# A change to a kernel

A Trainium2 kernel in raw Bass. Each change is traced through the code before it is run; then its result is given, and at the end why.

## The inputs

From the reference program:

~~~python
kernel_name = 'mk_gnn_preln_d1_gnn_r8_fece94'
_drawn_inputs = setup_inputs
def setup_inputs(seed: int=0):
    np.random.seed(seed)
    _w = jnp.asarray
    def _rec_inputs():
        import jax
        import jax.numpy as jnp
        _gk = jax.random.key(seed)
        x = -6.415e-05 + 1 * jax.random.normal(jax.random.fold_in(_gk, 1), (1250, 1024), jnp.float32)
        _s = jax.random.randint(jax.random.fold_in(_gk, 2), (20000,), 0, 1250, jnp.int32)
        _d = jax.random.randint(jax.random.fold_in(_gk, 3), (20000,), 0, 1250, jnp.int32)
        _loop = jnp.arange(1250, dtype=jnp.int32)
        src = jnp.concatenate([_s, _d, _loop])
        dst = jnp.concatenate([_d, _s, _loop])
        _o = jnp.argsort(dst, stable=True)
        src = src[_o]
        dst = dst[_o]
        return (x, src, dst)
    x, src, dst = _rec_inputs()
    def _L0_gnn_setup():
        import jax, jax.numpy as jnp
        import numpy as np
        N_NODES = 1250
        N_EDGES = 10000
        D = 1024
        def _sage_sum(h, src, dst, Ws, Wn, b):
            h_neigh = jax.ops.segment_sum(h[src], dst, num_segments=N_NODES)
            return h @ Ws + h_neigh @ Wn + b
        key = jax.random.key(seed)
        ks = jax.random.split(key, 8)
        s = 1.0 / np.sqrt(D)
        x = jax.random.normal(ks[0], (N_NODES, D), dtype=jnp.float32)
        edge_index = jax.random.randint(ks[1], (2, N_EDGES), 0, N_NODES, dtype=jnp.int32)
        Ws1 = jax.random.normal(ks[2], (D, D), dtype=jnp.float32) * s
        Wn1 = jax.random.normal(ks[3], (D, D), dtype=jnp.float32) * s
        b1 = jnp.zeros((D,), dtype=jnp.float32)
        Ws2 = jax.random.normal(ks[4], (D, D), dtype=jnp.float32) * s
        Wn2 = jax.random.normal(ks[5], (D, D), dtype=jnp.float32) * s
        b2 = jnp.zeros((D,), dtype=jnp.float32)
        return {'x': x, 'edge_index': edge_index, 'Ws1': Ws1, 'Wn1': Wn1, 'b1': b1, 'Ws2': Ws2, 'Wn2': Wn2, 'b2': b2}
    _L0_gnn_all = _L0_gnn_setup()
    _L0_gnn_in = {k: v for k, v in _L0_gnn_all.items() if k in ('Ws1', 'Wn1', 'b1', 'Ws2', 'Wn2', 'b2')}
    del _L0_gnn_all
    return {'x': x, 'src': src, 'dst': dst, 'L0_gnn_Ws1': _L0_gnn_in['Ws1'], 'L0_gnn_Wn1': _L0_gnn_in['Wn1'], 'L0_gnn_b1': _L0_gnn_in['b1'], 'L0_gnn_Ws2': _L0_gnn_in['Ws2'], 'L0_gnn_Wn2': _L0_gnn_in['Wn2'], 'L0_gnn_b2': _L0_gnn_in['b2']}
def setup_inputs(seed=0):
    import zlib
    import numpy as np
    out = dict(_drawn_inputs(seed))
    spreads = {'L0_gnn_b1': (0.0, 0.8), 'L0_gnn_b2': (0.0, 0.8)}
    factors = {}
    for name, (base, spread) in spreads.items():
        noise = np.random.default_rng([zlib.crc32(name.encode()), seed]).standard_normal(out[name].shape)
        drawn = base * np.exp(spread * noise) if base else spread * noise
        out[name] = jnp.asarray(drawn.astype(out[name].dtype))
    for name, factor in factors.items():
        out[name] = (out[name] * factor).astype(out[name].dtype)
    return out
~~~

## The kernel

This version passes the check below. Parts that the changes do not touch are left out, as marked.

~~~python
import concourse.bass as bass
from concourse import mybir
from contextlib import ExitStack
F32 = mybir.dt.float32
F32R = mybir.dt.float32r
F16 = mybir.dt.float16
I32 = mybir.dt.int32
ALU = mybir.AluOpType
ACT = mybir.ActivationFunctionType
P = 128
N = 1250
D = 1024
E = 41250
KF = D // P
NT = -(-N // P)
LAST = N - (NT - 1) * P
NPAD = NT * P
HALF = D // 2
# ... lines 19 to 88 stand in the diff
        base = up(nc.sbuf_base)
        def at(name, shape, dt, offset):
            return nc.alloc_sbuf_tensor_at(name, shape, dt, offset=base + offset)
        def sem(name):
            return ctx.enter_context(nc.semaphore(name))
        AT0 = 2 * KF * N * 4
        R0 = AT0 + NT * NPAD * 4
        W0 = R0 + 2 * HALF * 4 * NT
        HT = at("HT", [P, 2, KF, N], F32R, 0)
        AT = at("AT", [P, NT, NPAD], F32R, AT0)
        xin = at("xin", [P, NT, D], F32, AT0)
        hbuf = at("hbuf", [P, 2, D], F32, AT0 + NT * D * 4)
# ... lines 101 to 123 stand in the diff
        W_st_raw = at("W_st_raw", [P, 2, KF, P], F32, ST0)
        y_st = at("y_st", [P, 2, NT, P], F32R, ST0 + 2 * D * 4)
# ... lines 126 to 128 left out
        b2_sb = at("b2_sb", [P, HALF], F32, W0 + KF * 2 * HALF * 4 + 2 * HALF * 4)
        o = max(C0, ST0 + 2 * D * 4 + 2 * NPAD * 4)
# ... lines 131 to 173 stand in the diff
        tile_done = sem("tile_done"); y2_hi = sem("y2_hi"); tile_freed = sem("tile_freed")
        x2_in = [sem(f"x2_in_{i}") for i in range(2)]; x2_biased = sem("x2_biased")
# ... lines 176 to 183 stand in the diff
        def _(sp):
# ... lines 185 to 198 left out
            sp.dma_start(edge_ints[:, 0, :], src.rearrange("(p e) -> p e", p=EP)).then_inc(edges_in, 16)
            sp.dma_start(edge_ints[:, 1, :], dst.rearrange("(p e) -> p e", p=EP)).then_inc(edges_in, 16)
            for t in range(1, 5):
                load_x_tile(t)
                if t < 4:
                    load_w(wn1, 0, 2 * (t - 1))
# ... lines 205 to 211 stand in the diff
            load_w(wn1, 0, 7)
            for t in range(5, NT):
                load_x_tile(t)
            with nc.allow_non_contiguous_dma("4 KB bias as a column for each feature tile"):
                sp.dma_start(b1_sb[:, :], b1.rearrange("(k p) -> p k", p=P)).then_inc(consts_in, 16)
# ... lines 217 to 226 stand in the diff
                (half, t), r = divmod(i, NT), rows_of(i % NT)
# ... lines 228 to 236 left out
            for what, n in sync_order():
                if what == "slab":
                    slab_used(0, n)
                    load_w(wn1, 1, n)
# ... lines 241 to 266 stand in the diff
                    load_w_st(j)
# ... lines 268 to 287 left out
            for half in range(2):
# ... lines 289 to 309 left out
                sp.dma_start(out[(NT - 1) * P:N, half * HALF:(half + 1) * HALF],
                             x_out[:LAST, (NT - 1) % 2, :]).then_inc(out_saved[(NT - 1) % 2], 16)
# ... lines 312 to 314 left out
        def _(pool):
            nc.gpsimd.memset(minus_half[:, :], -0.5).then_inc(pool_self, 1)
# ... lines 317 to 324 stand in the diff
            nc.gpsimd.memset(ident[:, :], 0.0).then_inc(pool_self, 1)
# ... lines 326 to 331 stand in the diff
                nc.gpsimd.tensor_tensor(W[:, k, LO, :], W_raw[:, k, LO, :], W[:, k, HI, :].bitcast(F32),
                                        ALU.subtract).then_inc(w_lo, 1)
# ... lines 334 to 337 left out
            for t in range(NT):
# ... lines 339 to 346 left out
                pool.wait_ge(norm_self, 2 * t + 2)
# ... lines 348 to 363 stand in the diff
                pool.wait_ge(b2_in, 16 * (half + 1))
# ... lines 365 to 370 left out
        def _(act):
# ... lines 372 to 402 left out
            for i in range(2, EARLY):
                save_y1(i)
# ... lines 405 to 455 stand in the diff
            def y_st_high(j):
                act.wait_ge(yst_in, 32 * j + 32)
                nc.scalar.activation(y_st[:, HI, 0:NT - 1, :], y_st_raw[:, LO, 0:NT - 1, :], ACT.Copy).then_inc(yst_hi, 1)
                nc.scalar.activation(y_st[:LAST, HI, NT - 1, :], y_st_raw[:LAST, LO, NT - 1, :], ACT.Copy).then_inc(yst_hi, 1)
            def h1_save(j, parity):
                act.wait_ge(h1_done, j + 1)
                for c, (o_, w_) in enumerate(CH):
                    nc.scalar.activation(h1T[:, bass.ds(j, 1), o_:o_ + w_], PS[:, CHBANK[parity][c], 0:w_].unsqueeze(1),
# ... lines 464 to 470 stand in the diff
                    h1_save(2 * q + parity, parity)
# ... lines 472 to 501 left out
        def _(dve):
            count = [0]
            def chain(ins):
                ins.then_inc(dve_self, 1)
                count[0] += 1
                dve.wait_ge(dve_self, count[0])
# ... lines 508 to 515 left out
            def low_of_h(t):
                r, b = rows_of(t), 2 * (t % 2)
                dve.wait_ge(ht_hi, t + 1)
                nc.vector.tensor_tensor(
                    HT[:, LO, :, t * P:t * P + r],
                    PSF[:, b * 512:b * 512 + D].rearrange("p (k c) -> p k c", k=KF)[:, :, 0:r],
# ... lines 522 to 541 stand in the diff
                    low_of_h(t - 2)
                if t == 2:
                    sample_edges()
                if t == 3:
                    dve.wait_ge(counted, 1)
                    chain(nc.vector.tensor_scalar(row_f[:, :], PS[0:1, 5, 0:NW], float(SAMPLE), float(-SAMPLE), ALU.mult, ALU.add))
                    chain(nc.vector.tensor_scalar(row_f[:, :], row_f[:, :], 0.0, None, ALU.max))
# ... lines 549 to 596 stand in the diff
                                        ALU.subtract).then_inc(w_lo, 1)
            with dve.Fori(0, KF) as j:
                dve.wait_ge(wst_hi, j + 1)
                nc.vector.tensor_tensor(W_st[:, LO, :, :], W_st_raw[:, LO, :, :], W_st[:, HI, :, :].bitcast(F32),
                                        ALU.subtract).then_inc(wst_lo, 1)
# ... lines 602 to 620 left out
            for half in range(2):
# ... lines 622 to 629 left out
                for t in range(NT):
# ... lines 631 to 637 left out
                    nc.vector.tensor_tensor(x_out[:r, i, :], PS[:r, RING34[n % 4], :], x_out[:r, i, :],
# ... lines 639 to 650 stand in the diff
                    ins = nc.tensor.matmul(PS[:r, bank, :], HT[:, a, k, t * P:t * P + r], W[:, k, b, :],
                                           start=first and m == 0, stop=last and m == 2)
                return ins
            def y1_products(i, k, first, last):
# ... lines 655 to 660 left out
                ins = slab_products(bank, t, k, first, last)
                if last:
# ... lines 663 to 669 stand in the diff
                pe.wait_ge(h_ready, t + 1)
                if t >= 2:
                    pe.wait_ge(ht_lo, t - 1)
                for k in range(KF):
                    c = 2 * (t % 2) * 512 + k * P
                    last = nc.tensor.transpose(PSF[:, c:c + r], hbuf[:r, t % 2, k * P:(k + 1) * P], ident[:r, :r])
# ... lines 676 to 682 stand in the diff
                y1_products(i, k, k == 0, k == KF - 1)
            pe.wait_ge(ht_lo, NT)
            for what, *rest in stage1_order():
                n, step = (rest + [None])[0], rest[1:]
                if what == "y1":
                    i, k = n, step[0]
                    if i == 2 * NT - 1:
# ... lines 690 to 744 stand in the diff
                pe.wait_ge(wst_lo, j + 1)
                for k in range(KF):
                    for m, (a, b) in enumerate(PRODUCTS):
                        for c, (o_, w_) in enumerate(CH):
                            ins = nc.tensor.matmul(PS[:, banks[c], 0:w_], W_st[:, a, k, :], HT[:, b, k, o_:o_ + w_],
# ... lines 750 to 756 stand in the diff
                        for c, (o_, w_) in enumerate(CH):
                            ins = nc.tensor.matmul(PS[:, banks[c], 0:w_], y_st[:r, part, s, :].bitcast(dt),
                                                   AT[:r, s, o_:o_ + w_].bitcast(dt),
                                                   start=False, stop=s == NT - 1 and part == LO)
                ins.then_inc(h1_done, 1)
            def layer_two(half, dt):
# ... lines 763 to 774 left out
                for t in range(NT):
# ... lines 776 to 785 left out
                    for s in range(NT):
                        r = rows_of(s)
                        for part in (HI, LO):
                            ins = nc.tensor.matmul(PS[:rows_of(t), bank, :], AT[:r, s, t * P:t * P + rows_of(t)].bitcast(dt),
                                                   y2[:r, s, part, :].bitcast(dt),
# ... lines 791 to 797 stand in the diff
                    with pe.Fori(0, 2) as half:
                        layer_two(half, dt)
def kernel(x, src, dst, L0_gnn_Ws1, L0_gnn_Wn1, L0_gnn_b1, L0_gnn_Ws2, L0_gnn_Wn2, L0_gnn_b2):
# ... lines 801 to 805 left out
    for name, a in (("x", x), ("src", src), ("dst", dst), ("ws1", L0_gnn_Ws1), ("wn1", L0_gnn_Wn1), ("b1", L0_gnn_b1),
# ... lines 807 to 809 left out
        args.append(nc.dram_tensor(name + "_in", a.shape, mybir.dt.from_np(a.dtype), kind="ExternalInput").ap())
    args.append(nc.dram_tensor("out_0", (N, D), F32, kind="ExternalOutput").ap())
# ... lines 812 to 814 left out
~~~

## The check

Each version is built for the chip and then run in the instruction-level simulator with its race detector on. The run must end, and the outputs must be finite and agree with the reference within bounds. A version can fail by a data race, a semaphore race, a deadlock, NaN or inf, wrong values, a read of memory that it has not written, or a refusal by the build. The simulator fills memory that was never written with NaN and refuses most reads of bytes that still belong to an earlier tile.

## Change 1, to the kernel above

~~~diff
--- before.py
+++ after.py
@@ -19,70 +19,68 @@
 HI, LO = 0, 1
 PRODUCTS = ((HI, HI), (HI, LO), (LO, HI))
 CH = ((0, 418), (418, 416), (834, 416))
-WIN = 32
+WIN = 16
 NW = NPAD // WIN
 WPT = P // WIN
-ROW = 10
+ROW = 5
 EROWS = E // ROW
 SAMPLE = 3
 EP = 125
 EPP = E // EP
 RPP = EPP // ROW
 NSAMP = RPP // SAMPLE
-SLOTS = 8
-ACT_STEPS = (1, 5, 9)
+KEY = WIN + 2
+ANY = 8
+NCOL = NT * WIN
+GROUP = 3
+NG = -(-NW // GROUP)
+HOT = 4
 SLAB_LAG = 6
 EPS = 1e-5
-EXACT = 4096
 EARLY = 5
+LEAD, SPAN = 2, 110
 def up(size):
     return -(-size // 32) * 32
 def rows_of(t):
     return LAST if t == NT - 1 else P
+def group_of(w):
+    return w // GROUP
+def last_of_group(w):
+    return w % GROUP == GROUP - 1 or w == NW - 1
 def stage1_order():
-    order = []
-    for g in range(NT // 2):
-        tiles = [i for i in range(EARLY + 3 * g, EARLY + 3 * g + 3) if i < 2 * NT - 1]
-        units = [("y1", i, k) for i in tiles for k in range(KF)]
-        for n in (2 * g, 2 * g + 1):
-            mine = units[len(units) * (n % 2) // 2:len(units) * (n % 2 + 1) // 2]
-            for c in range(ROW + 1):
-                order += mine[len(mine) * c // (ROW + 1):len(mine) * (c + 1) // (ROW + 1)]
-                if c < ROW:
-                    order.append(("count", n, c))
-            if n < NT - 1:
-                order.append(("turn", n))
-    last = [("y1", 2 * NT - 1, k) for k in (5, 6, 7, 0, 1, 2, 3, 4)]
-    return order + last[:3] + [("turn", NT - 1)] + last[3:6] + [("check",)] + last[6:]
-def stage1_ends(*kinds):
+    slabs = [("y1", i, k) for i in range(EARLY, 2 * NT - 1) for k in range(KF)]
+    slabs += [("y1", 2 * NT - 1, k) for k in (5, 6, 7, 0, 1, 2, 3, 4)]
+    order, w = [], 0
+    for n, slab in enumerate(slabs):
+        order.append(slab)
+        while w < NW and LEAD + w * SPAN // NW <= n:
+            order.append(("count", w))
+            w += 1
+    return order[:-2] + [("check",)] + order[-2:]
+def y1_ends():
     events = stage1_order()
-    for p, event in enumerate(events):
-        y1_ends = event[0] == "y1" and event[1] not in [e[1] for e in events[p + 1:] if e[0] == "y1"]
-        if event[0] in kinds and (y1_ends or event[0] == "turn" or event[0] == "count" and event[2] == ROW - 1):
-            yield p, event[:2]
+    return {max(p for p, e in enumerate(events) if e[:2] == ("y1", i)): i for i in range(EARLY, 2 * NT)}
 def sync_order():
-    ends = dict(stage1_ends("y1", "turn"))
+    ends = y1_ends()
     for p, event in enumerate(stage1_order()):
         if event[:2] == ("y1", NT - 1):
             yield ("slab", event[2])
-        if event == ("turn", NT - 1):
+        if event == ("y1", 2 * NT - 1, 7):
             yield ("w_st", 0)
         if p in ends:
-            yield ends[p]
+            yield ("y1", ends[p])
 def scalar_order():
-    ends = dict(stage1_ends("y1", "count", "turn"))
+    ends = y1_ends()
     slabs = [p for p, event in enumerate(stage1_order()) if event[:2] == ("y1", NT - 1)]
     for p, event in enumerate(stage1_order()):
         if p in ends:
-            yield ends[p]
-        if event[0] == "count" and event[2] % 2:
-            n, i = divmod(event[1] * ROW + event[2] + 2, ROW)
-            if n < NT and i in ACT_STEPS:
-                yield ("onehot", n, i)
+            yield ("y1", ends[p])
+        if event[0] == "count" and last_of_group(event[1]):
+            yield ("count", group_of(event[1]))
         if p - SLAB_LAG in slabs:
             yield ("slab", slabs.index(p - SLAB_LAG))
 def gnn_kernel(nc, x, src, dst, ws1, wn1, b1, ws2, wn2, b2, out):
-    edge_rows = nc.dram_tensor("edge_rows", (EROWS + P + 3, 2 * ROW), F32, kind="Internal").ap()
+    edge_rows = nc.dram_tensor("edge_rows", (EROWS + P + 3, 3 * ROW), F32, kind="Internal").ap()
     y1_dram = nc.dram_tensor("y1_dram", (N, D), F32, kind="Internal").ap()
     ctx = ExitStack()
     with ctx:
@@ -101,23 +99,33 @@
         W = at("W", [P, KF, 2, HALF], F32R, W0)
         W_raw = at("W_raw", [P, KF, 2, HALF], F32, W0)
         o = R0
-        onehot_src = at("onehot_src", [P, SLOTS, N], F16, o); o += up(SLOTS * N * 2)
-        iota_f16 = at("iota_f16", [P, N], F16, o); o += up(N * 2)
-        DST0 = o
-        onehot_dst = at("onehot_dst", [P, WPT * ROW, WIN], F16, o); o += up(WPT * ROW * WIN * 2)
-        window_edges = at("window_edges", [P, NW, 2 * ROW], F32, o); o += up(NW * 2 * ROW * 4)
-        A_rows = at("A_rows", [P, N], F32, o); o += up(N * 4)
-        A_cols = at("A_cols", [P, NT, P], F32, o); o += up(NT * P * 4)
+        hot_m = at("hot_m", [P, HOT, ROW, P], F16, o); o += up(HOT * ROW * P * 2)
+        hot_n = at("hot_n", [P, HOT, ROW, NCOL], F16, o); o += up(HOT * ROW * NCOL * 2)
+        iota_m = at("iota_m", [P, P], F16, o); o += up(P * 2)
+        iota_n = at("iota_n", [P, NCOL], F16, o); o += up(NCOL * 2)
+        window_edges = at("window_edges", [P, NW, 3, ROW], F32, o); o += up(NW * 3 * ROW * 4)
+        win_start = at("win_start", [P, NW], F32, o); o += up(NW * 4)
+        row_f = at("row_f", [1, NW], F32, o); o += up(NW * 4)
+        row_i = at("row_i", [1, NW], I32, o); o += up(NW * 4)
         ident = at("ident", [P, P], F32, o); o += up(P * 4)
+        edges = at("edges", [EP, RPP, 3, ROW], F32, o); o += up(EPP * 3 * 4)
+        EDGE0 = o
+        edge_ints = at("edge_ints", [EP, 2, EPP], I32, o); o += up(2 * EPP * 4)
+        src_parts = at("src_parts", [EP, 2, EPP], I32, o); o += up(2 * EPP * 4)
+        samples = at("samples", [EP, NSAMP, NW], F16, o); o += up(NSAMP * NW * 2)
+        pad_row = at("pad_row", [P, 3 * ROW], F32, o); o += up(3 * ROW * 4)
+        assert o <= W0, o - W0
+        o = EDGE0
+        any_m = at("any_m", [P, 2, P], F16, o); o += up(2 * P * 2)
+        any_n = at("any_n", [P, 2, NT * P], F16, o); o += up(2 * NT * P * 2)
+        any_iota = at("any_iota", [P, NT, P], F16, o); o += up(NT * P * 2)
+        any_key = at("any_key", [EP, RPP, ROW], F32, o); o += up(EPP * 4)
+        zeros = at("zeros", [P, P], F16, o); o += up(P * 2)
+        any_cols = at("any_cols", [P, NT, P], F32, o); o += up(NT * P * 4)
         assert o <= W0, o - W0
         o = W0 + KF * 2 * HALF * 4
         y1_out = at("y1_out", [P, 2, HALF], F32, o); o += up(2 * HALF * 4)
-        onehot_dst_odd = at("onehot_dst_odd", [P, WPT * ROW, WIN], F16, o)
-        edges = at("edges", [EP, RPP, 2, ROW], F32, o); o += up(EPP * 2 * 4)
-        ONEHOT_DST = (onehot_dst, onehot_dst_odd)
         C0 = o
-        edge_ints = at("edge_ints", [EP, 2, EPP], I32, R0)
-        pad_row = at("pad_row", [P, 2 * ROW], F32, R0 + up(2 * EPP * 4))
         h1T = at("h1T", [P, KF, N], F32, R0)
         ST0 = W0 + 5 * 2 * HALF * 4
         W_st = at("W_st", [P, 2, KF, P], F32R, ST0)
@@ -131,43 +139,33 @@
         b1_sb = at("b1_sb", [P, KF], F32, o); o += up(KF * 4)
         stats = at("stats", [P, 2, 2, 6], F32, o); o += up(2 * 2 * 6 * 4)
         mv = at("mv", [P, 2, 2], F32, o); o += 32
-        iota32 = at("iota32", [P, WIN], F32, o); o += up(WIN * 4)
-        degree = at("degree", [P, NT], F32, o); o += 64
-        check = at("check", [P, 2], F32, o); o += 32
+        degree = at("degree", [P, NG], F32, o); o += up(NG * 4)
+        check = at("check", [P, 1], F32, o); o += 32
         ones = at("ones", [P, 1], F32, o); o += 32
+        ones_f16 = at("ones_f16", [P, 1], F16, o); o += 32
         norm = at("norm", [P, 2, 2], F32, o); o += 32
         unused = at("unused", [P, 8], F32, o); o += 32
         minus_half = at("minus_half", [P, 1], F32, o); o += 32
-        flags_f = at("flags_f", [P, 4], F32, o); o += 32
-        flags = at("flags", [1, 2], I32, o); o += 32
-        early = AT0 + (NT + 2) * D * 4
-        samples = at("samples", [EP, NW], F32, early)
-        row_f = at("row_f", [1, NW], F32, early + NW * 4)
-        row_i = at("row_i", [1, NW], I32, early + 2 * NW * 4)
-        win_start = at("win_start", [P, NW], F32, early + 3 * NW * 4)
-        any_dst = at("any_dst", [P, 2, P], F16, DST0)
-        zeros = at("zeros", [P, P], F16, DST0 + 2 * P * 2)
+        flag_f = at("flag_f", [P, 1], F32, o); o += 32
+        flag = at("flag", [1, 1], I32, o); o += 32
         assert base + o <= nc.sbuf_usable_end, (base + o, nc.sbuf_usable_end)
         PS = ctx.enter_context(nc.psum_tensor("PS", [P, 8, 512], F32))
         PSF = PS[:, :, :].rearrange("p b n -> p (b n)")
         edges_in = sem("edges_in"); consts_in = sem("consts_in"); b2_in = sem("b2_in")
         x_in_t = [sem(f"x_in_{t}") for t in range(NT)]
         setup = sem("setup"); pool_self = sem("pool_self"); dve_self = sem("dve_self"); act_self = sem("act_self")
-        edges_cast = sem("edges_cast"); rows_saved = sem("rows_saved"); edges_back = sem("edges_back")
+        src_split = sem("src_split"); edges_cast = sem("edges_cast"); rows_saved = sem("rows_saved")
         sampled = sem("sampled"); counted = sem("counted"); row_found = sem("row_found")
         windows_in = [sem(f"windows_in_{a}") for a in range(NT)]
-        rebased = sem("rebased")
+        clipped = sem("clipped"); rebased = sem("rebased")
         var_ready = sem("var_ready"); norm_self = sem("norm_self"); norm_ready = sem("norm_ready")
         h_ready = sem("h_ready"); h_turned = sem("h_turned"); ht_hi = sem("ht_hi"); ht_lo = sem("ht_lo")
         w_raw = [sem(f"w_raw_{k}") for k in range(KF)]
         w_hi = sem("w_hi"); w_lo = sem("w_lo"); w_used = sem("w_used")
-        dst_ready = sem("dst_ready"); src_ready = sem("src_ready"); act_src_ready = sem("act_src_ready")
-        src_free = sem("src_free"); counts_saved = sem("counts_saved")
-        turned = sem("turned"); cols_ready = sem("cols_ready"); at_written = sem("at_written")
+        iotas = sem("iotas"); hot_ready = sem("hot_ready"); hot_free = sem("hot_free"); counts_saved = sem("counts_saved")
         y1_done = sem("y1_done"); y1_freed = sem("y1_freed"); y1_saved = [sem(f"y1_saved_{i}") for i in range(2)]
-        check_ready = sem("check_ready"); check_summed = sem("check_summed"); flags_ready = sem("flags_ready")
-        g_ready = sem("g_ready"); g_free = sem("g_free"); g_counts = sem("g_counts"); g_saved = sem("g_saved")
-        g_turned = sem("g_turned"); g_cols = sem("g_cols"); g_written = sem("g_written"); g_self = sem("g_self")
+        check_ready = sem("check_ready"); check_summed = sem("check_summed"); flag_ready = sem("flag_ready")
+        g_self = sem("g_self"); g_ready = sem("g_ready"); g_free = sem("g_free"); g_counts = sem("g_counts"); g_saved = sem("g_saved"); g_written = sem("g_written")
         wst_in = sem("wst_in"); wst_hi = sem("wst_hi"); wst_lo = sem("wst_lo"); wst_used = sem("wst_used")
         yst_in = sem("yst_in"); yst_hi = sem("yst_hi"); yst_lo = sem("yst_lo")
         h1_done = sem("h1_done"); h1_freed = sem("h1_freed"); h1_hi = sem("h1_hi"); h1_lo = sem("h1_lo")
@@ -176,8 +174,8 @@
         out_saved = [sem(f"out_saved_{i}") for i in range(2)]
         RING34 = (6, 7, 0, 1)
         BR1, Y1_BANKS = 6, 2
-        TURN = 3 * 512
-        ACH = ((0, 512), (512, 512), (1024, N - 1024))
+        COUNT_BANKS = (4, 5)
+        ACH = ((0, 4), (4, 4), (8, 2))
         CHBANK = ((0, 1, 2), (3, 4, 5))
         block = ctx.enter_context(nc.Block())
         @block.sync
@@ -205,7 +203,7 @@
                     load_w(wn1, 0, 2 * (t - 1) + 1)
             sp.wait_ge(setup, 1)
             sp.dma_start(edge_rows[EROWS:EROWS + P, :], pad_row[:, :]).then_inc(rows_saved, 16)
-            sp.wait_ge(edges_cast, 2)
+            sp.wait_ge(edges_cast, 3)
             sp.dma_start(edge_rows[0:EROWS, :].rearrange("(p r) c -> p (r c)", p=EP),
                          edges[:, :, :, :].rearrange("p r a c -> p (r a c)")).then_inc(rows_saved, 16)
             load_w(wn1, 0, 6)
@@ -217,10 +215,11 @@
             sp.wait_ge(rows_saved, 32)
             sp.wait_ge(row_found, 1)
             def load_windows(a):
-                with sp.Fori(a * WPT, (a + 1) * WPT) as w:
-                    r = sp.value_load(row_i[0:1, bass.ds(w, 1)], min_val=0, max_val=EROWS)
-                    sp.dma_start(window_edges[:, bass.ds(w, 1), :],
-                                 edge_rows[bass.ds(r, P), :].unsqueeze(1)).then_inc(windows_in[a], 16)
+                _, rows = nc.values_load_multi_w_load_instructions(
+                    row_i[0:1, a * WPT:(a + 1) * WPT], engines=(mybir.EngineType.SP,), min_val=0, max_val=EROWS)
+                for j in range(WPT):
+                    sp.dma_start(window_edges[:, a * WPT + j, :, :].rearrange("p f e -> p (f e)"),
+                                 edge_rows[bass.ds(rows[j], P), :]).then_inc(windows_in[a], 16)
             for a in range(2):
                 load_windows(a)
             def save_y1(i):
@@ -241,26 +240,17 @@
                 elif what == "w_st":
                     sp.wait_ge(w_used, KF - 1 + 3)
                     load_w_st(0)
-                elif what == "turn":
-                    sp.wait_ge(cols_ready, 2 * (n + 1) + 1)
-                    sp.dma_start(AT[:, 0:NT - 1, n * P:(n + 1) * P].bitcast(F32), A_cols[:, 0:NT - 1, :]).then_inc(at_written, 16)
-                    sp.dma_start(AT[:LAST, NT - 1, n * P:(n + 1) * P].bitcast(F32), A_cols[:LAST, NT - 1, :]).then_inc(at_written, 16)
                 else:
                     save_y1(n)
                     if n + 2 < NT:
                         load_windows(n + 2)
-            sp.wait_ge(flags_ready, 1)
-            redo = sp.value_load(flags[0:1, 0:1], min_val=0, max_val=1)
+            sp.wait_ge(flag_ready, 1)
+            redo = sp.value_load(flag[0:1, 0:1], min_val=0, max_val=1)
             with sp.If(redo != 0):
-                sp.dma_start(edges[:, :, :, :].rearrange("p r a c -> p (r a c)"),
-                             edge_rows[0:EROWS, :].rearrange("(p r) c -> p (r c)", p=EP)).then_inc(edges_back, 16)
-                sp.wait_ge(at_written, NT * 32)
-                for t in range(NT):
-                    sp.wait_ge(g_cols, 2 * t + 3)
-                    sp.dma_start(AT[:, 0:NT - 1, t * P:(t + 1) * P].bitcast(F32), A_cols[:, 0:NT - 1, :]).then_inc(g_written, 16)
-                    sp.dma_start(AT[:LAST, NT - 1, t * P:(t + 1) * P].bitcast(F32), A_cols[:LAST, NT - 1, :]).then_inc(g_written, 16)
-                    sp.wait_ge(g_written, 32 * t + 32)
-                sp.wait_ge(g_self, NT)
+                sp.wait_ge(counts_saved, NG)
+                for t in range(NT):
+                    sp.wait_ge(g_saved, t + 1)
+                    sp.dma_start(AT[:, :, t * P:(t + 1) * P].bitcast(F32), any_cols[:, :, :]).then_inc(g_written, 16)
             for j in range(KF):
                 if j:
                     sp.wait_ge(wst_used, j)
@@ -317,8 +307,7 @@
             nc.gpsimd.memset(pad_row[:, :], -1.0).then_inc(setup, 1)
             nc.gpsimd.iota(win_start[:, :], pattern=[[WIN, NW]], base=0, channel_multiplier=0,
                            allow_small_or_imprecise_dtypes=True).then_inc(setup, 1)
-            nc.gpsimd.memset(unused[:, 0:1], 0.0).then_inc(cols_ready, 1)
-            nc.gpsimd.memset(unused[:, 1:2], 0.0).then_inc(g_cols, 1)
+            nc.gpsimd.memset(unused[:, 0:1], 0.0).then_inc(hot_free, HOT)
             nc.gpsimd.memset(unused[:, 2:3], 0.0).then_inc(y1_freed, Y1_BANKS)
             nc.gpsimd.memset(unused[:, 3:4], 0.0).then_inc(h1_freed, 3 + 1)
             nc.gpsimd.memset(unused[:, 4:5], 0.0).then_inc(tile_freed, 4)
@@ -326,6 +315,7 @@
             pool.wait_ge(pool_self, 2)
             nc.gpsimd.affine_select(out=ident[:, :], in_=ident[:, :], compare_op=ALU.not_equal, fill=1.0,
                                     base=0, pattern=[[-1, P]], channel_multiplier=1).then_inc(setup, 1)
+            nc.gpsimd.memset(ones_f16[:, :], 1.0).then_inc(setup, 1)
             nc.gpsimd.memset(ones[:, :], 1.0).then_inc(setup, 1)
             def w_low(n, k):
                 pool.wait_ge(w_hi, n + 1)
@@ -348,16 +338,20 @@
                 nc.gpsimd.tensor_tensor(norm[:r, t % 2, 0:1], m[:, 0:1], norm[:r, t % 2, 1:2], ALU.mult).then_inc(norm_ready, 1)
                 w_low_pair(t - 1)
                 if t == 1:
-                    nc.gpsimd.iota(iota32[:, :], pattern=[[1, WIN]], base=0, channel_multiplier=0,
-                                   allow_small_or_imprecise_dtypes=True).then_inc(pool_self, 1)
-                    nc.gpsimd.iota(iota_f16[:, :], pattern=[[1, N]], base=0, channel_multiplier=0,
-                                   allow_small_or_imprecise_dtypes=True).then_inc(src_free, SLOTS)
+                    nc.gpsimd.iota(iota_m[:, :], pattern=[[1, P]], base=0, channel_multiplier=0,
+                                   allow_small_or_imprecise_dtypes=True).then_inc(iotas, 1)
+                    nc.gpsimd.iota(iota_n[:, :], pattern=[[KEY, NT], [1, WIN]], base=0, channel_multiplier=0,
+                                   allow_small_or_imprecise_dtypes=True).then_inc(iotas, 1)
             for a in range(NT):
                 pool.wait_ge(windows_in[a], WPT * 16)
-                tile_edges = window_edges[:, a * WPT:(a + 1) * WPT, ROW:]
-                nc.gpsimd.tensor_tensor(tile_edges, tile_edges,
-                                        win_start[:, a * WPT:(a + 1) * WPT].unsqueeze(2).to_broadcast([P, WPT, ROW]),
-                                        ALU.subtract).then_inc(rebased, 1)
+                src_tile = window_edges[:, a * WPT:(a + 1) * WPT, 1, :]
+                place = window_edges[:, a * WPT:(a + 1) * WPT, 2, :]
+                nc.gpsimd.tensor_tensor(place, place, win_start[:, a * WPT:(a + 1) * WPT].unsqueeze(2).to_broadcast([P, WPT, ROW]),
+                                        ALU.subtract).then_inc(clipped, 1)
+                pool.wait_ge(clipped, 2 * a + 1)
+                nc.gpsimd.tensor_scalar(place, place, -1.0, float(WIN), ALU.max, ALU.min).then_inc(clipped, 1)
+                pool.wait_ge(clipped, 2 * a + 2)
+                nc.gpsimd.tensor_tensor(src_tile, src_tile, place, ALU.add).then_inc(rebased, 1)
             for k in range(KF):
                 w_low(KF + k, k)
             for half in range(2):
@@ -405,51 +399,31 @@
             def w_st_high(j):
                 act.wait_ge(wst_in, 16 * j + 16)
                 nc.scalar.activation(W_st[:, HI, :, :], W_st_raw[:, LO, :, :], ACT.Copy).then_inc(wst_hi, 1)
-            def onehot(n, i):
-                slot = onehot_src[:, SLOTS - 1, :]
-                act.wait_ge(rebased, n + 1)
-                act.wait_ge(src_free, n * WPT * ROW + (i + 1) * WPT)
-                nc.scalar.activation(slot, iota_f16[:, :], ACT.Abs, scale=-1.0,
-                                     bias=window_edges[:, (n + 1) * WPT - 1, i:i + 1]).then_inc(act_self, 1)
-                act.wait_ge(act_self, n * len(ACT_STEPS) + ACT_STEPS.index(i) + 1)
-                nc.scalar.activation(slot, slot, ACT.Relu, scale=-1.0, bias=1.0).then_inc(act_src_ready, 1)
-            onehot(0, 1)
-            for what, n, *step in scalar_order():
+            def save_counts(g):
+                n = min(GROUP, NW - g * GROUP)
+                act.wait_ge(hot_free, HOT + g * GROUP + n)
+                nc.scalar.activation(
+                    AT[:, :, g * GROUP * WIN:(g * GROUP + n) * WIN].rearrange("p c (w d) -> p c w d", w=n),
+                    PS[:, COUNT_BANKS[g % 2], 0:n * NCOL].rearrange("p (w c d) -> p c w d", w=n, c=NT),
+                    ACT.Copy, accum_out=degree[:, g:g + 1]).then_inc(counts_saved, 1)
+            for what, n in scalar_order():
                 if what == "slab":
                     w_high(KF + n, n)
-                elif what == "onehot":
-                    onehot(n, step[0])
                 elif what == "count":
-                    act.wait_ge(src_free, SLOTS + (n + 1) * WPT * ROW)
-                    if n:
-                        act.wait_ge(turned, n)
-                    nc.scalar.activation(A_rows[:, :], PSF[:, 0:N], ACT.Copy,
-                                         accum_out=degree[:, n:n + 1]).then_inc(counts_saved, 1)
-                elif what == "turn":
-                    act.wait_ge(turned, n + 1)
-                    if n:
-                        act.wait_ge(at_written, 32 * n)
-                    nc.scalar.activation(A_cols[:, 0:NT - 1, :],
-                                         PSF[:, TURN:TURN + (NT - 1) * P].rearrange("p (s c) -> p s c", s=NT - 1), ACT.Copy).then_inc(cols_ready, 1)
-                    nc.scalar.activation(A_cols[:LAST, NT - 1, :], PSF[:LAST, TURN + (NT - 1) * P:TURN + NT * P], ACT.Copy).then_inc(cols_ready, 1)
+                    save_counts(n)
                 else:
                     if n == 2 * NT - 1:
                         w_st_high(0)
                     save_y1(n)
-            act.wait_ge(flags_ready, 1)
-            redo = act.value_load(flags[0:1, 0:1], min_val=0, max_val=1)
+            act.wait_ge(flag_ready, 1)
+            redo = act.value_load(flag[0:1, 0:1], min_val=0, max_val=1)
             with act.If(redo != 0):
-                act.wait_ge(at_written, 32 * NT)
                 for t in range(NT):
                     act.wait_ge(g_counts, t + 1)
-                    nc.scalar.activation(A_rows[:, :], PSF[:, 0:N], ACT.Copy).then_inc(g_saved, 1)
-                    act.wait_ge(g_turned, t + 1)
                     if t:
-                        act.wait_ge(g_written, 32 * t)
-                    nc.scalar.activation(A_cols[:, 0:NT - 1, :],
-                                         PSF[:, TURN:TURN + (NT - 1) * P].rearrange("p (s c) -> p s c", s=NT - 1), ACT.Copy).then_inc(g_cols, 1)
-                    nc.scalar.activation(A_cols[:LAST, NT - 1, :], PSF[:LAST, TURN + (NT - 1) * P:TURN + NT * P], ACT.Copy).then_inc(g_cols, 1)
-                act.wait_ge(g_written, 32 * NT)
+                        act.wait_ge(g_written, 16 * t)
+                    nc.scalar.activation(any_cols[:, :, :], PSF[:, 0:NT * P].rearrange("p (c d) -> p c d", c=NT),
+                                         ACT.Copy).then_inc(g_saved, 1)
             def stationary_high(j):
                 w_st_high(j)
                 y_st_high(j)
@@ -464,7 +438,6 @@
                                          ACT.Identity, bias=b1_sb[:, bass.ds(j, 1)]).then_inc(h1_freed, 1)
             act.wait_ge(consts_in, 16)
             y_st_high(0)
-            act.wait_ge(at_written, 32 * NT)
             with act.Fori(0, KF // 2 - 1) as q:
                 for parity in range(2):
                     stationary_high(2 * q + parity + 1)
@@ -522,20 +495,20 @@
                     HT[:, HI, :, t * P:t * P + r].bitcast(F32), ALU.subtract).then_inc(ht_lo, 1)
             def sample_edges():
                 dve.wait_ge(edges_in, 32)
-                for a in range(2):
-                    nc.vector.tensor_copy(edges[:, :, a, :], edge_ints[:, a, :].rearrange("p (r c) -> p r c", c=ROW)).then_inc(edges_cast, 1)
-                dve.wait_ge(edges_cast, 2)
+                nc.vector.tensor_scalar(src_parts[:, 0, :], edge_ints[:, 0, :], P - 1, None, ALU.bitwise_and).then_inc(src_split, 1)
+                nc.vector.tensor_scalar(src_parts[:, 1, :], edge_ints[:, 0, :], P.bit_length() - 1, None,
+                                        ALU.logical_shift_right).then_inc(src_split, 1)
+                nc.vector.tensor_copy(edges[:, :, 2, :], edge_ints[:, 1, :].rearrange("p (r c) -> p r c", c=ROW)).then_inc(edges_cast, 1)
+                dve.wait_ge(src_split, 1)
+                nc.vector.tensor_copy(edges[:, :, 0, :], src_parts[:, 0, :].rearrange("p (r c) -> p r c", c=ROW)).then_inc(edges_cast, 1)
+                dve.wait_ge(src_split, 2)
+                nc.vector.tensor_scalar(edges[:, :, 1, :], src_parts[:, 1, :].rearrange("p (r c) -> p r c", c=ROW), float(KEY), None,
+                                        ALU.mult).then_inc(edges_cast, 1)
+                dve.wait_ge(edges_cast, 1)
                 dve.wait_ge(setup, 2)
-                for q in range(NSAMP):
-                    s = edges[:, SAMPLE * q, 1, 0:1]
-                    if q == 0:
-                        chain(nc.vector.tensor_scalar(samples[:, :], win_start[:EP, :], s, None, ALU.is_gt))
-                    else:
-                        ins = nc.vector.scalar_tensor_tensor(samples[:, :], win_start[:EP, :], s, samples[:, :], ALU.is_gt, ALU.add)
-                        if q < NSAMP - 1:
-                            chain(ins)
-                        else:
-                            ins.then_inc(sampled, 1)
+                first = edges[:, :, 2, 0:1].rearrange("p (q s) o -> p q (s o)", s=SAMPLE)[:, :, 0:1]
+                nc.vector.tensor_tensor(samples[:, :, :], win_start[:EP, :].unsqueeze(1).to_broadcast([EP, NSAMP, NW]),
+                                        first.to_broadcast([EP, NSAMP, NW]), ALU.is_gt).then_inc(sampled, 1)
             for t in range(NT):
                 statistics(t)
                 if t >= 2:
@@ -549,48 +522,46 @@
                     nc.vector.tensor_copy(row_i[:, :], row_f[:, :]).then_inc(row_found, 1)
             low_of_h(NT - 2)
             low_of_h(NT - 1)
-            dve.wait_ge(pool_self, 3)
-            with dve.Fori(0, NT // 2) as pair:
-                for odd in range(2):
-                    a = pair * 2 + odd
-                    dve.wait_ge(rebased, a + 1)
-                    nc.vector.tensor_tensor(
-                        ONEHOT_DST[odd][:, :, :].rearrange("p (w i) m -> p w i m", w=WPT),
-                        window_edges[:, bass.ds(a * WPT, WPT), ROW:].unsqueeze(3).to_broadcast([P, WPT, ROW, WIN]),
-                        iota32[:, :].unsqueeze(1).unsqueeze(1).to_broadcast([P, WPT, ROW, WIN]),
-                        ALU.is_equal).then_inc(dst_ready, 1)
-                    for i in range(ROW):
-                        for j in range(WPT - (i in ACT_STEPS)):
-                            q = i * WPT + j
-                            dve.wait_ge(src_free, pair * (2 * WPT * ROW) + (odd * WPT * ROW + q + 1))
-                            nc.vector.tensor_scalar(onehot_src[:, q % SLOTS, :], iota_f16[:, :],
-                                                    window_edges[:, bass.ds(a * WPT + j, 1), i], None,
-                                                    ALU.is_equal).then_inc(src_ready, 1)
-            dve.wait_ge(counts_saved, NT)
-            nc.vector.reduce_sum(check[:, 0:1], degree[:, :], axis=mybir.AxisListType.X)
-            chain(nc.vector.reduce_max(check[:, 1:2], degree[:, :], axis=mybir.AxisListType.X))
-            nc.vector.tensor_scalar(check[:, 1:2], check[:, 1:2], float(EXACT), None, ALU.is_gt).then_inc(check_ready, 1)
+            dve.wait_ge(iotas, 2)
+            for w in range(NW):
+                if w % WPT == 0:
+                    dve.wait_ge(rebased, w // WPT + 1)
+                dve.wait_ge(hot_free, w + 1)
+                for i in range(ROW):
+                    nc.vector.tensor_scalar(hot_m[:, w % HOT, i, :], iota_m[:, :], window_edges[:, w, 0, i:i + 1], None,
+                                            ALU.is_equal)
+                    hot = nc.vector.tensor_scalar(hot_n[:, w % HOT, i, :], iota_n[:, :], window_edges[:, w, 1, i:i + 1], None,
+                                                  ALU.is_equal)
+                hot.then_inc(hot_ready, 1)
+            dve.wait_ge(counts_saved, NG)
+            nc.vector.reduce_sum(check[:, 0:1], degree[:, :], axis=mybir.AxisListType.X).then_inc(check_ready, 1)
             dve.wait_ge(check_summed, 1)
-            nc.vector.tensor_scalar(flags_f[0:1, 0:1], PS[0:1, 0, 0:1], float(E), None, ALU.not_equal)
-            chain(nc.vector.tensor_scalar(flags_f[0:1, 1:2], PS[0:1, 0, 1:2], 0.0, None, ALU.is_gt))
-            chain(nc.vector.tensor_tensor(flags_f[0:1, 1:2], flags_f[0:1, 0:1], flags_f[0:1, 1:2], ALU.max))
-            nc.vector.tensor_copy(flags[0:1, :], flags_f[0:1, 0:2]).then_inc(flags_ready, 1)
-            dve.wait_ge(flags_ready, 1)
-            redo = dve.value_load(flags[0:1, 0:1], min_val=0, max_val=1)
+            chain(nc.vector.tensor_scalar(flag_f[0:1, 0:1], PS[0:1, 0, 0:1], float(E), None, ALU.not_equal))
+            nc.vector.tensor_copy(flag[0:1, 0:1], flag_f[0:1, 0:1]).then_inc(flag_ready, 1)
+            dve.wait_ge(flag_ready, 1)
+            redo = dve.value_load(flag[0:1, 0:1], min_val=0, max_val=1)
             with dve.If(redo != 0):
+                for c in range(NT):
+                    nc.vector.tensor_scalar(any_iota[:, c, :], iota_m[:, :], float(c * ANY * KEY), None, ALU.add).then_inc(g_self, 1)
                 nc.vector.memset(zeros[:, :], 0.0).then_inc(g_free, 2)
-                dve.wait_ge(edges_back, 16)
-                with dve.Fori(0, NT) as t:
+                dve.wait_ge(g_self, NT)
+                for t in range(NT):
+                    if t:
+                        dve.wait_ge(g_ready, t * EPP)
+                    nc.vector.tensor_scalar(any_key[:, :, :], edges[:, :, 2, :], float(-t * P), -1.0, ALU.add, ALU.max).then_inc(g_self, 1)
+                    dve.wait_ge(g_self, NT + 3 * t + 1)
+                    nc.vector.tensor_scalar(any_key[:, :, :], any_key[:, :, :], float(P), None, ALU.min).then_inc(g_self, 1)
+                    dve.wait_ge(g_self, NT + 3 * t + 2)
+                    nc.vector.scalar_tensor_tensor(any_key[:, :, :], edges[:, :, 1, :], float(ANY), any_key[:, :, :],
+                                                   ALU.mult, ALU.add).then_inc(g_self, 1)
+                    dve.wait_ge(g_self, NT + 3 * t + 3)
                     with dve.Fori(0, RPP) as r:
                         for q in range(ROW):
-                            dve.wait_ge(g_free, t * EPP + r * ROW + (q + 1))
-                            nc.vector.tensor_scalar(onehot_src[:EP, q % 2, :], iota_f16[:EP, :],
+                            dve.wait_ge(g_free, r * ROW + (t * EPP + q + 1))
+                            nc.vector.tensor_scalar(any_m[:EP, q % 2, :], iota_m[:EP, :],
                                                     edges[:, bass.ds(r, 1), 0, q], None, ALU.is_equal)
-                            nc.vector.tensor_scalar(any_dst[:EP, q % 2, :], iota_f16[:EP, 0:P],
-                                                    edges[:, bass.ds(r, 1), 1, q], None, ALU.is_equal).then_inc(g_ready, 1)
-                    dve.wait_ge(g_ready, t * EPP + EPP)
-                    nc.vector.tensor_scalar(edges[:, :, 1, :], edges[:, :, 1, :], float(P), None, ALU.subtract).then_inc(g_self, 1)
-                    dve.wait_ge(g_self, t + 1)
+                            nc.vector.tensor_scalar(any_n[:EP, q % 2, :], any_iota[:EP, :, :].rearrange("p c d -> p (c d)"),
+                                                    any_key[:, bass.ds(r, 1), q], None, ALU.is_equal).then_inc(g_ready, 1)
             def w_low(n, k):
                 dve.wait_ge(w_hi, n + 1)
                 nc.vector.tensor_tensor(W[:, k, LO, :], W_raw[:, k, LO, :], W[:, k, HI, :].bitcast(F32),
@@ -639,12 +610,15 @@
                                             ALU.add).then_inc(tile_freed, 1)
         @block.tensor
         def _(pe):
-            def turn_counts(saved, saved_n, done):
-                pe.wait_ge(saved, saved_n)
-                for s in range(NT):
-                    r = rows_of(s)
-                    last = nc.tensor.transpose(PSF[:r, TURN + s * P:TURN + (s + 1) * P], A_rows[:, s * P:s * P + r], ident[:, :])
-                last.then_inc(done, 1)
+            def count_window(w):
+                g, col = group_of(w), w % GROUP * NCOL
+                pe.wait_ge(hot_ready, w + 1)
+                if w % GROUP == 0 and g >= 2:
+                    pe.wait_ge(counts_saved, g - 1)
+                for i in range(ROW):
+                    ins = nc.tensor.matmul(PS[:, COUNT_BANKS[g % 2], col:col + NCOL], hot_m[:, w % HOT, i, :],
+                                           hot_n[:, w % HOT, i, :], start=i == 0, stop=i == ROW - 1)
+                ins.then_inc(hot_free, 1)
             def slab_products(bank, t, k, first, last):
                 r = rows_of(t)
                 for m, (a, b) in enumerate(PRODUCTS):
@@ -663,7 +637,7 @@
                     ins.then_inc(y1_done, 1)
                 elif t == NT - 1:
                     ins.then_inc(w_used, 1)
-            pe.wait_ge(setup, 4)
+            pe.wait_ge(setup, 5)
             units = [(i, k) for i in range(EARLY) for k in range(KF)]
             for t in range(NT):
                 r = rows_of(t)
@@ -676,7 +650,10 @@
                 last.then_inc(h_turned, 1)
                 if t == 2:
                     pe.wait_ge(sampled, 1)
-                    nc.tensor.matmul(PS[0:1, 5, 0:NW], ones[:EP, :], samples[:, :], start=True, stop=True).then_inc(counted, 1)
+                    for q in range(NSAMP):
+                        ins = nc.tensor.matmul(PS[0:1, 5, 0:NW], ones_f16[:EP, :], samples[:, q, :],
+                                               start=q == 0, stop=q == NSAMP - 1)
+                    ins.then_inc(counted, 1)
                 for i, k in units[max(0, t - 2) * 4:max(0, t - 1) * 4]:
                     y1_products(i, k, k == 0, k == KF - 1)
             for i, k in units[(NT - 2) * 4:]:
@@ -690,55 +667,33 @@
                         y1_products(i, k, k == 5, k == 4)
                     else:
                         y1_products(i, k, k == 0, k == KF - 1)
-                elif what == "turn":
-                    if n:
-                        pe.wait_ge(cols_ready, 2 * n + 1)
-                    turn_counts(counts_saved, n + 1, turned)
                 elif what == "count":
-                    if step[0] == 0:
-                        pe.wait_ge(dst_ready, n + 1)
-                        if n:
-                            pe.wait_ge(counts_saved, n)
-                    i = step[0]
-                    by_act = sum(m <= i for m in ACT_STEPS)
-                    pe.wait_ge(src_ready, n * (WPT * ROW - len(ACT_STEPS)) + (i + 1) * WPT - by_act)
-                    if i in ACT_STEPS:
-                        pe.wait_ge(act_src_ready, n * len(ACT_STEPS) + by_act)
-                    for c, (o_, w_) in enumerate(ACH):
-                        for j in range(WPT):
-                            ins = nc.tensor.matmul(PS[j * WIN:(j + 1) * WIN, c, 0:w_],
-                                                   ONEHOT_DST[n % 2][:, j * ROW + i, :],
-                                                   onehot_src[:, (i * WPT + j) % SLOTS, o_:o_ + w_],
-                                                   start=i == 0, stop=i == ROW - 1)
-                    ins.then_inc(src_free, WPT)
+                    count_window(n)
                 else:
                     pe.wait_ge(check_ready, 1)
-                    nc.tensor.matmul(PS[0:1, 0, 0:2], ones[:, :], check[:, :], start=True, stop=True).then_inc(check_summed, 1)
-            pe.wait_ge(flags_ready, 1)
-            redo = pe.value_load(flags[0:1, 0:1], min_val=0, max_val=1)
-            wide = pe.value_load(flags[0:1, 1:2], min_val=0, max_val=1)
+                    nc.tensor.matmul(PS[0:1, 0, 0:1], ones[:, :], check[:, :], start=True, stop=True).then_inc(check_summed, 1)
+            pe.wait_ge(flag_ready, 1)
+            redo = pe.value_load(flag[0:1, 0:1], min_val=0, max_val=1)
             with pe.If(redo != 0):
-                pe.wait_ge(cols_ready, 2 * NT + 1)
-                with pe.Fori(0, NT) as t:
-                    pe.wait_ge(g_cols, t * 2 + 1)
+                for t in range(NT):
+                    if t:
+                        pe.wait_ge(g_saved, t)
                     pe.wait_ge(g_ready, t * EPP + 1)
-                    for c, (o_, w_) in enumerate(ACH):
-                        nc.tensor.matmul(PS[:, c, 0:w_], zeros[:EP, :], iota_f16[:EP, 0:w_], start=True, stop=False)
+                    for bank, (c, n) in enumerate(ACH):
+                        nc.tensor.matmul(PS[:, bank, 0:n * P], zeros[:EP, :], any_n[:EP, 0, c * P:(c + n) * P], start=True, stop=False)
                     with pe.Fori(0, RPP) as r:
                         for q in range(ROW):
-                            pe.wait_ge(g_ready, t * EPP + r * ROW + (q + 1))
-                            for c, (o_, w_) in enumerate(ACH):
-                                ins = nc.tensor.matmul(PS[:, c, 0:w_], any_dst[:EP, q % 2, :],
-                                                       onehot_src[:EP, q % 2, o_:o_ + w_], start=False, stop=False)
+                            pe.wait_ge(g_ready, r * ROW + (t * EPP + q + 1))
+                            for bank, (c, n) in enumerate(ACH):
+                                ins = nc.tensor.matmul(PS[:, bank, 0:n * P], any_m[:EP, q % 2, :],
+                                                       any_n[:EP, q % 2, c * P:(c + n) * P], start=False, stop=False)
                             ins.then_inc(g_free, 1)
-                    for c, (o_, w_) in enumerate(ACH):
-                        ins = nc.tensor.matmul(PS[:, c, 0:w_], zeros[:EP, :], iota_f16[:EP, 0:w_], start=False, stop=True)
+                    for bank, (c, n) in enumerate(ACH):
+                        ins = nc.tensor.matmul(PS[:, bank, 0:n * P], zeros[:EP, :], any_iota[:EP, c:c + n, :],
+                                               start=False, stop=True)
                     ins.then_inc(g_counts, 1)
-                    turn_counts(g_saved, t + 1, g_turned)
-                pe.wait_ge(g_cols, 2 * NT + 1)
-                pe.wait_ge(g_written, 32 * NT)
+                pe.wait_ge(g_written, 16 * NT)
             pe.wait_ge(y1_freed, Y1_BANKS + 2 * NT)
-            pe.wait_ge(cols_ready, 2 * NT + 1)
             def feature_tile(j, parity, dt):
                 banks = CHBANK[parity]
                 pe.wait_ge(h1_freed, j * 3 + 1)
@@ -750,7 +705,6 @@
                                                    start=k == 0 and m == 0, stop=False)
                 ins.then_inc(wst_used, 1)
                 pe.wait_ge(yst_lo, j * 2 + 2)
-                pe.wait_ge(at_written, 32 * NT)
                 for s in range(NT):
                     r = rows_of(s)
                     for part in (HI, LO):
@@ -791,7 +745,7 @@
                                                    start=False, stop=s == NT - 1 and part == LO)
                     ins.then_inc(tile_done, 1)
             for want, dt in ((0, F32R), (1, F32)):
-                with pe.If(wide == want):
+                with pe.If(redo == want):
                     with pe.Fori(0, KF // 2) as q:
                         for parity in range(2):
                             feature_tile(q * 2 + parity, parity, dt)
~~~

### Trace

1. Hunks in order.
 - Constants: `WIN` 32→16, `ROW` 10→5; new `KEY`, `ANY`, `GROUP`, `HOT`, `LEAD`, `SPAN`; the order generators are rewritten.
 - `edge_rows` goes to 3 fields. The R0 area holds `hot_m`, `hot_n`, `iota_m`, `iota_n`, `edges` and `samples`, with `any_*` laid over it. `edges` leaves the tail, so `C0` moves.
 - Semaphores: `hot_ready/hot_free`, `iotas`, `clipped`, `src_split`, `flag_ready`; the turn semaphores, `at_written` and `edges_back` go.
 - SP: `edges_cast` 3, windows by multi-load, no AT DMA on the normal path.
 - Pool: `ones_f16`, the two iotas, a clipped rebase.
 - ACT: `save_counts` writes AT straight from banks 4 and 5.
 - DVE: edge split, one sampling instruction, the one-hot loop, a single flag.
 - PE: `count_window`, 22 sampling matmuls, a new fallback, and `redo` chooses the dtype.

2. Space. R0 to W0 is 2·512·4·10 = 40960 bytes. Up to `EDGE0`: 5120+6400+256+320+4800+320+320+320+512+3968 = 22336. The first overlay adds 2656+2656+3520+64, giving 31232. The second adds 512+5120+2560+1344+256+5120, giving 37248. Both pass `assert o <= W0`. `C0` is now W0+36864, but `max(C0, ST0+...)` is W0+20480+18432 = W0+38912, exactly where `b2_sb` (36864+2048) and `y_st` end. The constants therefore do not slide under either.

3. Does the arithmetic of the keys alias? `edges` holds src&127, 18·(src>>7) and dst. Pool clips dst−16w to [−1,16] and adds it. `iota_n` is 18c+d with d in 0..15. Place −1 gives 18c−1, which is 18(c−1)+17; place 16 gives 18c+16; neither value is in the iota. The largest legal value is 177, exact in F16. Pad rows hold −1 in field 0, which matches nothing in `iota_m`. Out-of-window edges vanish.

4. Do windows cover their edges? RPP = 66, NSAMP = 22, so samples fall every 3 rows globally. The start row is max(0, 3·count−3), the last sampled row that begins below the window. It wastes at most 15 edges of 128·5 = 640. A window averages 16·33 = 528 edges with a deviation near 23, so overflow lies beyond four deviations and would set `redo`. Window 79 starts at row 8247 and ends at 8374, inside the pad rows written (8250..8377).

5. Is the edge preparation ordered on DVE? `dve.wait_ge(src_split, 1)` and `2` precede the reads of `src_parts`; `edges_cast` 1 is the dst copy, read by sampling. SP waits for 3, all three casts. Bit operations have int32 input and output, exact in raw-bit mode. `setup` now counts pad_row, win_start, ident, ones_f16, ones = 5, and PE waits for 5. The rearrange `(s o)` joins s (step 15) with a size-1 dim; the merged dim has one nontrivial step, so the view is expressible.

6. One-hot slots. `hot_free` starts at 4 from Pool. w=0..3 pass at once; w=4 waits for 5, so window 0 is consumed by PE; w=79 waits for 80, so window 75 is done, and it used slot 3 as 79 does. Could PE's and Pool's increments race? PE increments only after `hot_ready`, which follows DVE's first wait on Pool's +4, so they are ordered. Only the tenth DVE instruction increments `hot_ready`; the Trainium skill's PSUM page states that the VectorE queue is strict FIFO, and engine updates fire on completion, so the last covers the nine before it.

7. PSUM. A group has 3 windows of 160 columns, 480 ≤ 512, in bank 4 or 5. `start=i == 0` of the second window clears the bank's bits. Does that lose window one? The Trainium skill's PSUM page says only bits are cleared, not data, and window one has already stopped; its columns are disjoint. PE at g=2 waits `counts_saved` ≥ 1 before reusing bank 4; at g=26 it waits for 25, which includes group 24 in the same bank. ACT waits HOT+3g+n: 7 for group 0, 84 for group 26 (n=2), so every matmul is finished before its read. Transposes use banks 0–3; `BR1, Y1_BANKS = 6, 2` points y1 to 6 and 7, its exact line being left out. The sample in bank 5 is read by DVE before `row_found`, which precedes every `hot_ready`.

8. AT now overwrites `xin` and `hbuf` by ACT. DVE's reads of `xin` precede `hot_ready`; PE's transposes precede its counts; ACT's `hot_free` wait follows both. The lines of the normalisation are left out, but the visible chains require `h_ready` for all tiles before any count. AT columns reach 26·48+32 = 1280 and all ten source tiles, so no cell read later is unwritten.

9. Order and deadlock. There are 14·8+8 = 120 slabs. Window 0 follows slab 2, window 56 follows 2+77 = 79, window 79 follows 110. All counts precede the last nine slabs, so `order[-2:]` really is slabs 3 and 4. Window tile 7 is loaded after y1 5 (slab 7), tile 9 after y1 7 (slab 23), well ahead of slab 101. Tiles 2–6 depend on lines left out in the early SP loop, not altered. Pool finishes rebasing before half-one weights are needed at slab 40. ACT's lagged `w_high` waits on a load that needs only an earlier PE slab, so no cycle with `counts_saved`. `w_st` waits `w_used` 10 = 7+3, met at the third slab of tile 19.

10. Removed waits. PE loses `at_written` and `cols_ready`; `flag_ready` follows DVE's `counts_saved` 27, so AT is complete. ACT's removed `at_written` guarded `A_cols`, now gone; in the fallback PE's `g_written` 160 precedes `h1_done` and thus h1T. The sum of `degree` is 41250, exact in fp32. The wide flag is gone: on the normal path a count is at most 640, a small integer.

11. Fallback. any_iota reaches 1296+127 = 1423, exact in F16. `any_key` is rewritten only after `g_ready` t·330 from DVE itself; `g_free` starts at 2 for two slots, and ACT waits `g_written` before refilling `any_cols`. `any_n` slices are 512, 512, 256 columns, each within one bank.

12. SP's multi-load takes eight row values per tile, ten times. Does it exhaust registers? The Trainium skill does not say how many there are; no printed line shows a limit, so this remains a build risk and not a finding. Bounds hold: 8250+128 ≤ 8381.

13. Weighing: no fault follows from the printed lines. The riskiest access is ACT writing AT over the old input tiles, closed by `act.wait_ge(hot_free, HOT + g * GROUP + n)`. The remaining doubts are the builder's registers and the unit-dim rearrange. The forecast is a pass.

Verdict before the run: it passes the check (chance of passing: 82 in 100).

### Result

The version passed the check.

## Why change 1 passed

A near version was refused by the build:

~~~text
ValueError: I-1626: Engine Pool is invalid for TensorScalarPtr instruction. Must be DVE. A scalar_tensor_tensor runs only on the Vector engine (DVE), and the compiler refuses the program. Use nc.vector.scalar_tensor_tensor
  line 753, in kernel: gnn_kernel(nc, *args)
  line 295, in gnn_kernel: @block.gpsimd
  line 345, in _: nc.gpsimd.scalar_tensor_tensor(src_tile, src_tile, float(KEY), place, ALU.mult, ALU.add).then_inc(rebased, 1)
~~~

From that version to this one (the hunks that bear on the fault; 5 others are left out):

~~~diff
--- before.py
+++ after.py
@@ -31,4 +31,5 @@
 NSAMP = RPP // SAMPLE
 KEY = WIN + 2
+ANY = 8
 NCOL = NT * WIN
 GROUP = 3
@@ -343,5 +352,5 @@
                 nc.gpsimd.tensor_scalar(place, place, -1.0, float(WIN), ALU.max, ALU.min).then_inc(clipped, 1)
                 pool.wait_ge(clipped, 2 * a + 2)
-                nc.gpsimd.scalar_tensor_tensor(src_tile, src_tile, float(KEY), place, ALU.mult, ALU.add).then_inc(rebased, 1)
+                nc.gpsimd.tensor_tensor(src_tile, src_tile, place, ALU.add).then_inc(rebased, 1)
             for k in range(KF):
                 w_low(KF + k, k)
@@ -489,7 +500,9 @@
                                         ALU.logical_shift_right).then_inc(src_split, 1)
                 nc.vector.tensor_copy(edges[:, :, 2, :], edge_ints[:, 1, :].rearrange("p (r c) -> p r c", c=ROW)).then_inc(edges_cast, 1)
-                for f in range(2):
-                    dve.wait_ge(src_split, f + 1)
-                    nc.vector.tensor_copy(edges[:, :, f, :], src_parts[:, f, :].rearrange("p (r c) -> p r c", c=ROW)).then_inc(edges_cast, 1)
+                dve.wait_ge(src_split, 1)
+                nc.vector.tensor_copy(edges[:, :, 0, :], src_parts[:, 0, :].rearrange("p (r c) -> p r c", c=ROW)).then_inc(edges_cast, 1)
+                dve.wait_ge(src_split, 2)
+                nc.vector.tensor_scalar(edges[:, :, 1, :], src_parts[:, 1, :].rearrange("p (r c) -> p r c", c=ROW), float(KEY), None,
+                                        ALU.mult).then_inc(edges_cast, 1)
                 dve.wait_ge(edges_cast, 1)
                 dve.wait_ge(setup, 2)
@@ -530,5 +543,5 @@
             with dve.If(redo != 0):
                 for c in range(NT):
-                    nc.vector.tensor_scalar(any_iota[:, c, :], iota_m[:, :], float(c * (P + 2)), None, ALU.add).then_inc(g_self, 1)
+                    nc.vector.tensor_scalar(any_iota[:, c, :], iota_m[:, :], float(c * ANY * KEY), None, ALU.add).then_inc(g_self, 1)
                 nc.vector.memset(zeros[:, :], 0.0).then_inc(g_free, 2)
                 dve.wait_ge(g_self, NT)
@@ -540,5 +553,5 @@
                     nc.vector.tensor_scalar(any_key[:, :, :], any_key[:, :, :], float(P), None, ALU.min).then_inc(g_self, 1)
                     dve.wait_ge(g_self, NT + 3 * t + 2)
-                    nc.vector.scalar_tensor_tensor(any_key[:, :, :], edges[:, :, 1, :], float(P + 2), any_key[:, :, :],
+                    nc.vector.scalar_tensor_tensor(any_key[:, :, :], edges[:, :, 1, :], float(ANY), any_key[:, :, :],
                                                    ALU.mult, ALU.add).then_inc(g_self, 1)
                     dve.wait_ge(g_self, NT + 3 * t + 3)
~~~

The easiest place to break was the key `18·(src>>7) + place`. The near version formed it on Pool with `nc.gpsimd.scalar_tensor_tensor(src_tile, src_tile, float(KEY), place, ALU.mult, ALU.add)`. The build refused it at that call: "A scalar_tensor_tensor runs only on the Vector engine (DVE)". That rule comes from the message.

The passing version moves the multiply to DVE: `nc.vector.tensor_scalar(edges[:, :, 1, :], ..., float(KEY), None, ALU.mult)`. SP's `sp.wait_ge(edges_cast, 3)` covers it before the rows are saved. Of that instruction Pool keeps only the add, `nc.gpsimd.tensor_tensor(src_tile, src_tile, place, ALU.add)`, a form it already used in the kernel before.

Field 1 of `edges` now holds a multiple of 18, so the fallback, which reads it, had to follow. `any_iota` steps by `float(c * ANY * KEY)` = 144c and `any_key` multiplies by `float(ANY)`, giving 8·18 = 144. The places -1 and 128 give 144c-1 and 144c+128, both outside 144c to 144c+127. The fallback's remaining `scalar_tensor_tensor` is on `nc.vector`. The fallback was likely not run, since each window's 640 loaded edges exceed its mean 528 by over four deviations.

On a chip. No chip run of this version is shown, and a pass in the simulator leaves that open.

The trace in hindsight. The forecast was right. Steps 2, 3, 4, 7, 9 and 11 recount correctly: 37248 of 40960 bytes, largest key 177, 84 for the last group, 120 slabs, 1423.

Steps 3, 6, 7 and 9 close the aliasing, slot, bank and order risks. No step tested whether Pool may issue its three rebase instructions; step 3 took "adds it" as given, and that is where the near version failed.

Steps 7, 8 and 9 partly rest on left-out lines. Step 6 infers that the tenth completion covers the nine before it from a page that states a FIFO queue and updates at completion, but not that inference.

The result settles step 12's registers and the `(s o)` view for the build. Step 11's fallback was likely not run.

To carry over. When per-element arithmetic is placed on Pool, check that Pool accepts that instruction form: the build refuses `scalar_tensor_tensor` there. If a scale then moves into stored data, recheck every other reader of that field.
